# Batch-pipelined transformer layer with self-attention, cross-attention and GELU feed-forward

A Trainium2 kernel in raw Bass, and a series of changes to it. Each change is traced through the code, then its result is given.

The kernel runs 32 batches through a software pipeline. Each turn works on six batches at once, in the stages L, N, A, B, T and F, whose offsets are in `PHASE`. The tensor engine does the projections, transposes, scores and weighted sums; the scalar engine does the copies, exponentials and GELU; the vector engine does the statistics, maxima, rotations and most low halves of split operands; the Pool engine does the powers, the residual copies and the low halves of the GELU output, and the sync queue moves data. Every engine runs its own `body` in program order and meets the others only through semaphores, which `Event.at` turns into counts per batch. Shared tiles and PSUM banks are passed on in the order of lists such as `bank_uses` and `t_use`: a new user waits for the event of the entry in front of it for the same bank or slot.

## The inputs

The reference program's inputs, by name, type and shape:

~~~text
x: float32 [32, 256, 256]
cond_1024: float32 [32, 256]
ctx_1024: float32 [32, 77, 256]
L0_xcond_ln1_w: float32 [512, 256]
L0_xcond_ln1_b: float32 [512]
L0_xcond_ln2_w: float32 [512, 256]
L0_xcond_ln2_b: float32 [512]
L0_xcond_ln3_w: float32 [512, 256]
L0_xcond_ln3_b: float32 [512]
L0_xcond_qkv_w: float32 [768, 256]
L0_xcond_sa_out_w: float32 [256, 256]
L0_xcond_q_w: float32 [256, 256]
L0_xcond_k_w: float32 [256, 256]
L0_xcond_v_w: float32 [256, 256]
L0_xcond_ca_out_w: float32 [256, 256]
L0_xcond_ffn_w1: float32 [1024, 256]
L0_xcond_ffn_b1: float32 [1024]
L0_xcond_ffn_w2: float32 [256, 1024]
L0_xcond_ffn_b2: float32 [256]
~~~

## The kernel

This version passes the check below. Parts that the changes do not touch are left out, as marked.

~~~python
from contextlib import ExitStack
import concourse.bass as bass
from concourse import mybir
B, L, D, H, DH, DFF, LC = 32, 256, 256, 16, 16, 1024, 77
P = 128
NT = L // P
NC = D // P
NF = DFF // P
NPAIR = H // 2
SROW = P // 2
NS = 3 * DH
NSM = NS + 2
VW = 32
GRP = P // VW
NG = H // GRP
LCE = LC + LC % 2
EPS = 1e-5
SCALE = 1.0 / DH ** 0.5
A_STACKS = NPAIR
B_STACKS = NPAIR // 2 + 2
A_MAX, B_MAX = NT * NPAIR, NT * NPAIR // 2
A_EXP, B_EXP = H, H // 2
NSLOT = 8
PHASE = {"L": 2, "N": 1, "A": 0, "B": -1, "T": -2, "F": -3}
FIRST_LOOP, END_LOOP = 4, B - 2
# ... lines 26 to 39 left out
    def at(self, batch, k=None):
        if batch.reg is None and batch.off > B - 1:
            batch, k = Batch(None, B - 1), None
        v = batch.times(self.per * self.inc, self.inc * (self.per if k is None else k))
        return self.held if isinstance(v, int) and v <= 0 else (self.sem, v)
# ... lines 45 to 78 left out
def layer_kernel(nc, x, ctx, cond_t, rope, wqkv, wsa, wq, wkv, wca, w1, w2, lnw, lnb, b1, b2, out):
    f32, f32r = mybir.dt.float32, mybir.dt.float32r
    ALU, ACT, AX = mybir.AluOpType, mybir.ActivationFunctionType, mybir.AxisListType
    x_d = x.rearrange("b (t p) d -> b p t d", p=P)
    out_d = out.rearrange("b (t p) d -> b p t d", p=P)
    with ExitStack() as es:
        def sb(name, shape, dt=f32):
            return es.enter_context(nc.sbuf_tensor(name, shape, dt))
        def sem(name):
            return es.enter_context(nc.semaphore(name))
        def event(name, per, inc=1):
            return Event(sem(name), per, inc, HELD)
        names = [("qkv", NC * 3 * D, wqkv), ("sa", NC * D, wsa), ("q", NC * D, wq), ("kv", NC * 2 * D, wkv),
                 ("w1", NC * DFF, w1), ("w2", NF * D, w2), ("ca", NC * D, wca)]
        w_at, total = {}, 0
        for n, cols, _ in names:
            w_at[n] = (total, cols)
            total += cols
        w_hi, w_lo = sb("w_hi", [P, total], f32r), sb("w_lo", [P, total], f32r)
        def weight(name, chunks):
            a, cols = w_at[name]
            return (w_hi[:, a:a + cols].rearrange("p (c n) -> p c n", c=chunks),
                    w_lo[:, a:a + cols].rearrange("p (c n) -> p c n", c=chunks))
        ident, ident_r = sb("ident", [P, P]), sb("ident_r", [P, P], f32r)
        rope_t = sb("rope_t", [P, NT, 3, 8])
        gb = sb("gb", [P, 3, 4, B])
        lnb_t = sb("lnb_t", [P, 12])
        b1_t, b2_t = sb("b1_t", [P, NF]), sb("b2_t", [P, D])
        minus_half = sb("minus_half", [P, NT])
        fence = {s: sb(f"fence_{s}", [P, 1]) for s in "ABC"}
        act_fence = sb("act_fence", [P, 1])
        pool_fence = sb("pool_fence", [P, 32])
        cond_s = sb("cond_s", [P, NC, B])
        x_in, xa, xt, xc = (sb(n, [P, NT, D]) for n in ("x_in", "xa", "xt", "xc"))
        ctx_in = sb("ctx_in", [LC, D])
        xn = {"A": sb("xn_A", [P, NT, D]), "B": sb("xn_BC", [P, NT, D])}
        xn["C"] = xn["B"]
        stats = {s: sb(f"stats_{s}", [P, NT, 6]) for s in "ABC"}
        mv = {s: sb(f"mv_{s}", [P, NT, 2]) for s in "ABC"}
        ve = {s: sb(f"ve_{s}", [P, NT]) for s in "ABC"}
        rstd = {s: sb(f"rstd_{s}", [P, NT]) for s in "ABC"}
        t_f = sb("t_f", [P, NC, L])
        t_hi = {s: sb(f"t_hi_{s}", [P, NC, L], f32r) for s in "ABC"}
        t_lo = {s: sb(f"t_lo_{s}", [P, NC, L], f32r) for s in "ABC"}
        c_hi, c_lo = sb("c_hi", [P, NC, LC], f32r), sb("c_lo", [P, NC, LC], f32r)
        rot_c = sb("rot_c", [P, NT, 2 * D])
        rot_s = sb("rot_s", [P, 2 * D])
        rk_c, rk_s = sb("rk_c", [LC, D]), sb("rk_s", [LC, D])
        q_nat = sb("q_nat", [P, NT, H, SROW], f32r)
        k_nat = sb("k_nat", [P, NT, H, SROW], f32r)
        q_st = {s: sb(f"q_st_{s}", [P, NPAIR, L], f32r) for s in "AB"}
        k_st_a = sb("k_st_a", [P, NPAIR, L], f32r)
        k_st_b = sb("k_st_b", [P, NPAIR, 2, P], f32r)
        v_a = sb("v_a", [P, NT, H, VW])
        v_b = sb("v_b", [LC, H, VW])
        mx = {s: sb(f"mx_{s}", [P, NT, H]) for s in "AB"}
        nm = {s: sb(f"nm_{s}", [P, NT, 2, 2, NPAIR], f32r) for s in "AB"}
        m_rows_t = sb("m_rows_t", [4 * H, L], f32r)
        m_t = {"A": m_rows_t[0:2 * H, :], "B": m_rows_t[2 * H:4 * H, :]}
# ... lines 138 to 145 left out
        for name in ("gen", "maxs", "exps", "pvs"):
            pair = es.enter_context(nc.psum_tensor(name, [P, 2 * 512], f32))
# ... lines 148 to 152 left out
        HELD = (w_hi_ready, 1)
        x_loaded, ctx_loaded, out_stored = (event(n, 1, 16) for n in ("x_loaded", "ctx_loaded", "out_stored"))
        xa_loaded, xt_copied, xc_made = event("xa_loaded", 1, 16), event("xt_copied", 1), event("xc_made", 1)
        def per_layer(what, stages, per, inc=1):
            return {s: event(f"{s}_{what}", per[s] if isinstance(per, dict) else per, inc) for s in stages}
        stat_done, mv_done, var_done = (per_layer(n, "ABC", k) for n, k in (("stat", NT), ("mv", NT), ("var", 1)))
        rstd_done, xn_done, ln_t = (per_layer(n, "ABC", k) for n, k in (("rstd", 1), ("xn", NT), ("lnT", 1)))
        t_done, thi_done, tlo_done = (per_layer(n, "ABC", k) for n, k in (("t", NC), ("thi", 1), ("tlo", 1)))
        ctx_t, ctx_hi, ctx_lo = event("ctx_t", 1), event("ctx_hi", 1), event("ctx_lo", 1)
        a_proj, b_kv, b_q = event("a_proj", NT + 1), event("b_kv", 1), event("b_q", 1)
        v_ready = per_layer("v", "AB", 1)
        TILES = {"A": NT, "B": NT + 1}
        cos_done, sin_done = (per_layer(n, "AB", TILES) for n in ("cos", "sin"))
        rot_done = per_layer("rot", "AB", {s: 2 * n for s, n in TILES.items()})
        PIECES = {"A": 2 * NT, "B": NT + 1}
        nhi_done = per_layer("nhi", "AB", PIECES)
        nlo_done = per_layer("nlo", "AB", PIECES)
        STACKS, MAXES, EXPS = ({"A": a, "B": b} for a, b in ((A_STACKS, B_STACKS), (A_MAX, B_MAX), (A_EXP, B_EXP)))
        st_t = per_layer("stT", "AB", STACKS)
        qst_done = per_layer("qst", "AB", NPAIR // 2)
        kst_done = per_layer("kst", "AB", NPAIR // 2)
        score, mx_done = per_layer("score", "AB", MAXES), per_layer("mx", "AB", MAXES)
        nmhi_done, nm_done = per_layer("nmhi", "AB", NT), per_layer("nm", "AB", NT)
        m_tr, m_copied, m_rows = (per_layer(n, "AB", 1) for n in ("mT", "mcopy", "mrows"))
        m_rows = {s: Event(e.sem, 2, 16, HELD) for s, e in m_rows.items()}
        shifted, p_done = per_layer("shifted", "AB", EXPS), per_layer("p", "AB", EXPS)
        pv, o_copied = per_layer("pv", "AB", NG), per_layer("ocopy", "AB", 2)
        o_nat, rden_done, on_done = (per_layer(n, "AB", NT) for n in ("onat", "rden", "on"))
        o_tr, ohi_done, olo_done = (per_layer(n, "AB", 1) for n in ("oT", "ohi", "olo"))
        proj_out = per_layer("proj", "ABC", 1)
        res_done = per_layer("res", "ABC", 1)
        table_loaded = event("table_loaded", 2)
        f1, gelu_done = event("f1", NF // 2), event("gelu", NF)
        hhi_done, hlo_done = event("hhi", NF // 2), event("hlo", NF // 2)
        bank_uses = [("Fout", ("gen", 0), res_done["C"], 1),
                     ("BlnT", ("gen", 1), t_done["B"], NC),
                     ("NlnT", ("gen", 1), t_done["A"], NC),
                     ("Bkv", ("gen", 1), v_ready["B"], 1)]
        for k in range(NPAIR // 2):
            bank_uses += [(f"Aqst{k}", ("exps", 0), qst_done["A"], k + 1),
                          (f"Akst{k}", ("exps", 1), kst_done["A"], k + 1)]
        bank_uses += [(f"Ascore{k}", ("maxs", k % 2), mx_done["A"], k + 1) for k in range(A_MAX)]
        bank_uses += [(f"Tshift{k}", ("exps", k % 2), p_done["B"], k + 1) for k in range(B_EXP)]
        bank_uses += [(f"Tpv{k}", ("pvs", k), o_copied["B"], k + 1) for k in range(2)]
        bank_uses += [("AmT", ("maxs", 0), m_copied["A"], 1),
                      ("Ton0", ("exps", 0), on_done["B"], 1), ("Ton1", ("exps", 1), on_done["B"], 2),
                      ("Bq", ("pvs", 0), sin_done["B"], NT + 1),
                      ("ToT", ("maxs", 1), olo_done["B"], 1),
                      ("Tout", ("maxs", 0), res_done["B"], 1)]
        bank_uses += [(f"Ashift{k}", ("exps", k % 2), p_done["A"], k + 1) for k in range(A_EXP)]
        bank_uses += [("Apv0", ("pvs", 0), o_copied["A"], 1)]
        bank_uses += [("Nqk0", ("gen", 1), sin_done["A"], 1)]
        b_stack_banks = (("gen", 0), ("pvs", 1))
        bank_uses += [(f"Bkst{k}", b_stack_banks[k % 2], kst_done["B"], 2 * k + 2) for k in range(2)]
        bank_uses += [(f"Bqst{k}", b_stack_banks[k % 2], qst_done["B"], k + 1) for k in range(NPAIR // 2)]
        bank_uses += [("ActxT", ("maxs", 1), ctx_lo, 1)]
        bank_uses += [(f"Bscore{k}", ("maxs", k % 2), mx_done["B"], k + 1) for k in range(B_MAX)]
        bank_uses += [("Apv1", ("pvs", 1), o_copied["A"], 2),
                      ("TlnT", ("gen", 0), t_done["C"], NC),
                      ("Nqk1", ("gen", 0), sin_done["A"], 2),
                      ("BmT", ("maxs", 0), m_copied["B"], 1)]
        bank_uses += [(f"Tf{k}", ("maxs", 1 - k % 2), gelu_done, 2 * k + 2) for k in range(NF // 2)]
        bank_uses += [("Aon0", ("exps", 0), on_done["A"], 1), ("Aon1", ("exps", 1), on_done["A"], 2),
                      ("AoT", ("exps", 0), olo_done["A"], 1),
                      ("Aout", ("exps", 1), res_done["A"], 1),
                      ("Nv", ("gen", 1), v_ready["A"], 1)]
        bank_of = {name: where for name, where, _, _ in bank_uses}
        def bank(name):
            return psum[bank_of[name]]
        def halves(t):
            return t[:].rearrange("p c n -> p (c n)")
        block = es.enter_context(nc.Block())
        @block.sync
        def _(sp):
# ... lines 227 to 229 left out
            for k, t in enumerate((rot_c, o_st, h_f)):
                const(t[:].rearrange("p a b -> p (a b)").rearrange("p (c n) -> p c n", c=NC),
                      lnw[k].rearrange("(c p) n -> p c n", p=P))
            const(lnb_t[:], lnb)
# ... lines 234 to 243 left out
            def max_rows(bt, s):
                sp.wait_ge(*m_copied[s].at(bt))
                for par in range(2):
                    row, r0 = SROW * par + NS, 2 * par * NPAIR
                    sp.dma_start(q_st[s][row:row + 2, :, :].bitcast(f32),
                                 m_t[s][r0:r0 + 2 * NPAIR, :].bitcast(f32)).then_inc(m_rows[s].sem, 16)
            @of_batch
            def load_input(bt):
# ... lines 252 to 254 left out
            def store(bt):
                sp.wait_ge(*res_done["C"].at(bt))
                sp.dma_start(out_d[bt.times(1)], xc[:]).then_inc(out_stored.sem, 16)
            @of_batch
            def load(bt):
# ... lines 260 to 263 left out
            def body(L_, N, A, B_, T, F):
                load_input(L_)
                max_rows(A, "A")
                store(F)
                load(A)
                max_rows(B_, "B")
# ... lines 270 to 272 left out
        def _(pool):
# ... lines 274 to 276 left out
            g.memset(ident[:], 0.0).then_inc(pool_zeroed, 1)
            g.memset(minus_half[:], -0.5).then_inc(const_ready, 1)
            g.memset(v_a_ht[:, :, DH:VW], 0.0).then_inc(pool_zeroed, 1)
            g.memset(v_b[:, :, DH:VW], 0.0).then_inc(pool_zeroed, 1)
# ... lines 281 to 298 left out
            def power(bt, s):
                pool.wait_ge(*var_done[s].at(bt))
                pool.wait_ge(*xn_done[s].at(bt + -1))
                g.tensor_tensor(rstd[s][:], ve[s][:], minus_half[:], ALU.pow).then_inc(rstd_done[s].sem, 1)
            @of_batch
            def residual_and_bias(bt):
                pool.wait_ge(*xn_done["C"].at(bt))
                pool.wait_ge(*out_stored.at(bt + -1))
                g.tensor_tensor(xc[:], xt[:], b2_t[:, None, :].to_broadcast([P, NT, D]), ALU.add)\
                    .then_inc(xc_made.sem, 1)
            @of_batch
            def move_residual(bt):
                pool.wait_ge(*xn_done["B"].at(bt))
                pool.wait_ge(*xc_made.at(bt + -1))
                g.tensor_tensor(pool_fence[:, 0:1], minus_half[:, 0:1], minus_half[:, 0:1], ALU.mult)
                g.tensor_copy(xt[:], xa[:]).then_inc(xt_copied.sem, 1)
# ... lines 315 to 321 left out
            def body(L_, N, A, B_, T, F):
                power(T, "C")
                power(L_, "A")
                residual_and_bias(T)
                move_residual(B_)
                gelu_low(T, 0)
                gelu_low(T, 1)
                power(A, "B")
                gelu_low(T, 2)
                gelu_low(T, 3)
            run_turns(pool, [], body)
        @block.scalar
        def _(act):
            s_ = nc.scalar
            t_use = Reuse(HELD, [("B", 0, tlo_done["B"], 1), ("N", 0, tlo_done["A"], 1), ("T", 0, tlo_done["C"], 1)])
            p_use = Reuse(HELD, [(f"T{k}", k, pv["B"], k // 2 + 1) for k in range(B_EXP)]
                          + [(f"A{h}", h % NSLOT, pv["A"], h // GRP + 1) for h in range(A_EXP)])
            o_use = Reuse(HELD, [(f"T{k}", k, o_nat["B"], NT) for k in range(2)]
                          + [(f"A{k}", k, o_nat["A"], NT) for k in range(2)])
            oh_use = Reuse(HELD, [("T", 0, proj_out["B"], 1), ("A", 0, proj_out["A"], 1)])
            nat_use = Reuse(HELD, [("B", 0, st_t["B"], B_STACKS), ("N", 0, st_t["A"], A_STACKS)])
            h_use = Reuse(HELD, [(f"T{k}", k % 2, hlo_done, k + 1) for k in range(NF // 2)])
            def column(ln, c, bt):
                return gb[:, ln, c, bt.off:bt.off + 1] if bt.reg is None else gb[:, ln, c, bass.ds(bt.times(1), 1)]
            @of_batch
            def load_table(bt, k, function):
                act.wait_ge(*table_loaded.at(bt, k))
                s_.activation(act_fence[:], minus_half[:, 0:1], function).then_inc(table_loaded.sem, 1)
            @of_batch
            def modulate(bt, phase, s):
                ln = "ABC".index(s)
                act.wait_ge(*ln_t[s].at(bt))
                act.wait_ge(*t_use.before(phase, bt))
                for c in range(NC):
                    s_.activation(t_f[:, c, :], bank(phase + "lnT")[:, c * L:(c + 1) * L], ACT.Identity,
                                  scale=column(ln, c, bt), bias=column(ln, NC + c, bt)).then_inc(t_done[s].sem, 1)
            @of_batch
            def context_high(bt):
                act.wait_ge(*ctx_t.at(bt))
                act.wait_ge(*b_kv.at(bt + -1))
                s_.activation(halves(c_hi), bank("ActxT")[:, 0:NC * LC], ACT.Copy).then_inc(ctx_hi.sem, 1)
            @of_batch
            def values_self(bt):
                act.wait_ge(*a_proj.at(bt, NT + 1))
                act.wait_ge(*pv["A"].at(bt + -1))
                s_.activation(v_a[:].rearrange("p t h w -> p (t h) w")[:, :, 0:DH],
                              bank("Nv").rearrange("p (a d) -> p a d", d=DH), ACT.Copy).then_inc(v_ready["A"].sem, 1)
            @of_batch
            def values_cross(bt):
                act.wait_ge(*b_kv.at(bt))
                act.wait_ge(*sin_done["B"].at(bt, 1))
                act.wait_ge(*pv["B"].at(bt + -1))
                s_.activation(v_b[:, :, 0:DH], bank("Bkv")[0:LC, D:2 * D].rearrange("p (h d) -> p h d", d=DH),
                              ACT.Copy).then_inc(v_ready["B"].sem, 1)
            def stack_high(s, src, dst, blocks):
                out_ = dst[:, :, 0:NS].rearrange("p h (b d) -> p h b d", d=DH)[:, :, blocks, :]
                s_.activation(out_, src.rearrange("p (h d) -> p h d", d=DH)[:, :, None, :]
                              .to_broadcast([out_.shape[0], H, 2, DH]), ACT.Copy).then_inc(nhi_done[s].sem, 1)
            @of_batch
# ... lines 381 to 386 left out
            @of_batch
            def stack_high_cross(bt, k):
                act.wait_ge(*rot_done["B"].at(bt, 2 * k + 2))
                if k == 0:
                    act.wait_ge(*nat_use.before("B", bt))
                    stack_high("B", rk_c[:, :], k_nat[0:LC, 0], slice(0, 2))
                else:
                    stack_high("B", rot_c[:, k - 1, 0:D], q_nat[:, k - 1], slice(0, 3, 2))
            @of_batch
            def stacks_self(bt, k):
                act.wait_ge(*st_t["A"].at(bt, 2 * k + 1))
                if k == 0:
                    act.wait_ge(*shifted["A"].at(bt + -1))
                s_.activation(q_st["A"][:, 2 * k:2 * k + 2, :], bank(f"Aqst{k}").rearrange("p (a n) -> p a n", a=2),
                              ACT.Copy).then_inc(qst_done["A"].sem, 1)
                act.wait_ge(*st_t["A"].at(bt, 2 * k + 2))
                s_.activation(k_st_a[:, 2 * k:2 * k + 2, :], bank(f"Akst{k}").rearrange("p (a n) -> p a n", a=2),
                              ACT.Copy).then_inc(kst_done["A"].sem, 1)
            @of_batch
            def stack_q_cross(bt, k):
                act.wait_ge(*st_t["B"].at(bt, 2 + k + 1))
                if k == 0:
                    act.wait_ge(*shifted["B"].at(bt + -1))
                s_.activation(q_st["B"][:, 2 * k:2 * k + 2, :], bank(f"Bqst{k}").rearrange("p (a n) -> p a n", a=2),
                              ACT.Copy).then_inc(qst_done["B"].sem, 1)
            @of_batch
            def max_rows(bt, s):
                act.wait_ge(*m_tr[s].at(bt))
                act.wait_ge(*m_rows[s].at(bt + -1))
                s_.activation(m_t[s], bank(s + "mT")[0:2 * H, 0:L], ACT.Copy).then_inc(m_copied[s].sem, 1)
            @of_batch
            def exps(bt, phase, s, k, rows):
                act.wait_ge(*shifted[s].at(bt, k + 1))
                act.wait_ge(*p_use.before(f"{phase}{k}", bt))
                s_.activation(probs[0:rows, k % NSLOT, :], bank(f"{phase}shift{k}")[0:rows, :], ACT.Exp,
                              scale=SCALE).then_inc(p_done[s].sem, 1)
            @of_batch
            def outputs(bt, phase, s, k):
                act.wait_ge(*pv[s].at(bt, 2 * k + 2))
                act.wait_ge(*o_use.before(f"{phase}{k}", bt))
                s_.activation(o_st[:, k, :], bank(f"{phase}pv{k}"), ACT.Copy).then_inc(o_copied[s].sem, 1)
            @of_batch
            def output_high(bt, phase, s):
                act.wait_ge(*o_tr[s].at(bt))
                act.wait_ge(*oh_use.before(phase, bt))
                s_.activation(halves(o_hi), bank(phase + "oT"), ACT.Copy).then_inc(ohi_done[s].sem, 1)
            @of_batch
            def gelu(bt, k):
                act.wait_ge(*f1.at(bt, k + 1))
                act.wait_ge(*h_use.before(f"T{k}", bt))
                for j in range(2):
                    s_.activation(h_f[:, k % 2, j * L:(j + 1) * L], bank(f"Tf{k}")[:, j * L:(j + 1) * L],
                                  ACT.Gelu, bias=b1_t[:, 2 * k + j:2 * k + j + 1]).then_inc(gelu_done.sem, 1)
            act.wait_ge(gb_ready, 12)
            act.wait_ge(const_ready, 5)
            act.wait_ge(w_lo_ready, len(names))
            def body(L_, N, A, B_, T, F):
                stacks_self(A, 0)
                stacks_self(A, 1)
                load_table(T, 0, ACT.Exp)
                stacks_self(A, 2)
                modulate(B_, "B", "B")
                stacks_self(A, 3)
                exps(T, "T", "B", 0, LC)
                exps(T, "T", "B", 1, LC)
                exps(T, "T", "B", 2, LC)
                exps(T, "T", "B", 3, LC)
                modulate(N, "N", "A")
                exps(T, "T", "B", 4, LC)
                exps(T, "T", "B", 5, LC)
                outputs(T, "T", "B", 0)
                exps(T, "T", "B", 6, LC)
                exps(T, "T", "B", 7, LC)
                outputs(T, "T", "B", 1)
                max_rows(A, "A")
                stack_high_cross(B_, 0)
                values_cross(B_)
                stack_high_cross(B_, 1)
                output_high(T, "T", "B")
                stack_high_cross(B_, 2)
                for h in range(A_EXP):
                    exps(A, "A", "A", h, P)
                    if 6 <= h < 10:
                        stack_q_cross(B_, h - 6)
                    if h == 9:
                        context_high(A)
                    if h == 11:
                        outputs(A, "A", "A", 0)
                    if h == 12:
                        modulate(T, "T", "C")
                load_table(T, 1, ACT.Gelu)
                outputs(A, "A", "A", 1)
                max_rows(B_, "B")
                gelu(T, 0)
                stacks_high_self(N, 0)
                gelu(T, 1)
                output_high(A, "A", "A")
                stacks_high_self(N, 1)
                gelu(T, 2)
                values_self(N)
                gelu(T, 3)
            run_turns(act, [t_use, p_use, o_use, oh_use, h_use, nat_use], body)
        @block.vector
        def _(dve):
            v = nc.vector
            for k, (n, cols, _) in enumerate(names):
# ... lines 493 to 496 left out
                if k == 0:
                    dve.wait_ge(gb_product, 1)
                    for m in range(12):
                        v.tensor_scalar(gb[:, m // 4, m % 4, :], psum["gen", 0][:, m * B:(m + 1) * B],
                                        lnb_t[:, m:m + 1], 1.0 if m % 4 < NC else 0.0, ALU.add, ALU.add)\
                            .then_inc(gb_ready, 1)
            dve.wait_ge(gb_ready, 12)
# ... lines 504 to 512 left out
            @of_batch
            def split_norm(bt, s):
                dve.wait_ge(*t_done[s].at(bt))
                dve.wait_ge(*norm_used[s].at(bt + -1))
                v.tensor_copy(t_hi[s][:], t_f[:]).then_inc(thi_done[s].sem, 1)
                dve.wait_ge(*thi_done[s].at(bt))
                v.tensor_tensor(t_lo[s][:], t_f[:], t_hi[s][:].bitcast(f32), ALU.subtract)\
                    .then_inc(tlo_done[s].sem, 1)
# ... lines 521 to 526 left out
            def rotation(s, bt, k, src, cos_out, sin_out, t, rows):
# ... lines 528 to 533 left out
                v.tensor_tensor(cv, sv, cosv, ALU.mult).then_inc(cos_done[s].sem, 1)
                v.tensor_tensor(ov, sv, sinv, ALU.mult).then_inc(sin_done[s].sem, 1)
                dve.wait_ge(*sin_done[s].at(bt, k + 1))
                for half in range(2):
                    v.tensor_tensor(cv[:, :, half, :], cv[:, :, half, :], ov[:, :, 1 - half, :], ALU.add)\
# ... lines 539 to 550 left out
            def rotate_cross_q(bt, t):
                if t == 0:
                    dve.wait_ge(*b_q.at(bt))
                dve.wait_ge(*rot_use.before(f"B{t}", bt))
                dve.wait_ge(*rots_use.before(f"B{t}", bt))
                rotation("B", bt, t + 1, bank("Bq")[:, t * D:(t + 1) * D], rot_c[:, t, 0:D], rot_s[:, 0:D], t, P)
# ... lines 557 to 566 left out
            @of_batch
            def stack_low_cross(bt, k):
                if k == 0:
                    dve.wait_ge(*nat_use.before("B", bt))
                    stack_low("B", bt, 0, rk_c[:, :], k_nat[0:LC, 0], 2)
                else:
                    stack_low("B", bt, k, rot_c[:, k - 1, 0:D], q_nat[:, k - 1], 1)
            @of_batch
            def stack_k_cross(bt, k):
                dve.wait_ge(*st_t["B"].at(bt, k + 1))
                if k == 0:
                    dve.wait_ge(*shifted["B"].at(bt + -1))
                for par in range(2):
                    r = slice(SROW * par, SROW * (par + 1))
                    v.tensor_copy(k_st_b[r, 4 * k:4 * k + 4, par, 0:LC],
                                  bank(f"Bkst{k}")[r, :].rearrange("p (a n) -> p a n", a=4)[:, :, 0:LC])\
                        .then_inc(kst_done["B"].sem, 1)
            @of_batch
            def statistics(bt, s, src, ready):
                dve.wait_ge(*ready.at(bt))
                for t in range(NT):
                    v.bn_stats(stats[s][:, t, :], src[:, t, :]).then_inc(stat_done[s].sem, 1)
            @of_batch
            def variance(bt, s):
                dve.wait_ge(*stat_done[s].at(bt))
                v.memset(fence[s][:], 0.0)
                for t in range(NT):
                    v.bn_aggr(mv[s][:, t, :], stats[s][:, t, :]).then_inc(mv_done[s].sem, 1)
                dve.wait_ge(*mv_done[s].at(bt))
                dve.wait_ge(*rstd_done[s].at(bt + -1))
                v.tensor_scalar(ve[s][:], mv[s][:, :, 1], EPS, None, ALU.add).then_inc(var_done[s].sem, 1)
            @of_batch
            def normalise(bt, phase, s, src):
                dve.wait_ge(*rstd_done[s].at(bt))
                dve.wait_ge(*xn_use.before(phase, bt))
                for t in range(NT):
                    v.tensor_scalar(xn[s][:, t, :], src[:, t, :], mv[s][:, t, 0:1], rstd[s][:, t:t + 1],
                                    ALU.subtract, ALU.mult).then_inc(xn_done[s].sem, 1)
            @of_batch
            def maxima_self(bt, k):
                t, pair, par = k // NPAIR, 2 * (k % NPAIR // 2), k % 2
                dve.wait_ge(*score["A"].at(bt, k + 1))
                if k == 0:
                    dve.wait_ge(*nm_done["A"].at(bt + -1))
                v.reduce_max(mx["A"][:, t, :].rearrange("p (a q) -> p q a", q=2)[:, par, pair:pair + 2],
                             bank(f"Ascore{k}").rearrange("p (a n) -> p a n", a=2), AX.X).then_inc(mx_done["A"].sem, 1)
# ... lines 613 to 622 left out
            def negate(bt, s, t):
                dve.wait_ge(*mx_done[s].at(bt, (t + 1) * MAXES[s] // NT))
                if t == 0:
                    dve.wait_ge(*m_tr[s].at(bt + -1))
                mv_ = mx[s][:, t, :].rearrange("p (a q) -> p q a", q=2)
                v.tensor_scalar(nm[s][:, t, :, 0, :], mv_, -1.0, None, ALU.mult).then_inc(nmhi_done[s].sem, 1)
                dve.wait_ge(*nmhi_done[s].at(bt, t + 1))
                v.scalar_tensor_tensor(out=nm[s][:, t, :, 1, :], in0=mv_, scalar=-1.0,
                                       in1=nm[s][:, t, :, 0, :].bitcast(f32), op0=ALU.mult,
                                       op1=ALU.subtract).then_inc(nm_done[s].sem, 1)
            @of_batch
            def divide(bt, phase, s, t):
                dve.wait_ge(*o_nat[s].at(bt, t + 1))
                src = bank(f"{phase}on{t}").rearrange("p (h w) -> p h w", w=VW)
                if t == 0:
                    dve.wait_ge(*on_use.before(phase, bt))
                v.reciprocal(rden[:, t, :], src[:, :, DH]).then_inc(rden_done[s].sem, 1)
                dve.wait_ge(*rden_done[s].at(bt, t + 1))
                v.tensor_tensor(o_n[:, t, :].rearrange("p (h d) -> p h d", d=DH), src[:, :, 0:DH],
                                rden[:, t, :, None].to_broadcast([P, H, DH]), ALU.mult).then_inc(on_done[s].sem, 1)
            @of_batch
            def output_low(bt, phase, s):
                dve.wait_ge(*ohi_done[s].at(bt))
                dve.wait_ge(*ol_use.before(phase, bt))
                v.tensor_tensor(halves(o_lo), bank(phase + "oT"), halves(o_hi).bitcast(f32), ALU.subtract)\
                    .then_inc(olo_done[s].sem, 1)
            @of_batch
            def residual(bt, phase, s, acc, there):
                dve.wait_ge(*proj_out[s].at(bt))
                dve.wait_ge(*there.at(bt))
                v.tensor_tensor(halves(acc), bank(phase + "out"), halves(acc), ALU.add).then_inc(res_done[s].sem, 1)
            @of_batch
            def gelu_high(bt, k):
                dve.wait_ge(*gelu_done.at(bt, 2 * k + 2))
                if k == 0:
                    dve.wait_ge(*proj_out["C"].at(bt + -1))
                v.tensor_copy(h_hi[:, 2 * k:2 * k + 2, :],
                              h_f[:, k % 2, :].rearrange("p (c n) -> p c n", c=2)).then_inc(hhi_done.sem, 1)
            def body(L_, N, A, B_, T, F):
                for k in range(A_MAX):
                    maxima_self(A, k)
                    if k == 5:
                        split_norm(B_, "B")
                    if k == 12:
                        split_norm(N, "A")
                    if k == NPAIR - 1:
                        negate(A, "A", 0)
                negate(A, "A", 1)
                rotate_cross_k(B_)
                divide(T, "T", "B", 0)
                divide(T, "T", "B", 1)
                rotate_cross_q(B_, 0)
                rotate_cross_q(B_, 1)
                output_low(T, "T", "B")
                for k in range(NT + 1):
                    stack_low_cross(B_, k)
                residual(T, "T", "B", xt, xt_copied)
                statistics(T, "C", xt, res_done["B"])
                variance(T, "C")
                residual(F, "F", "C", xc, xc_made)
                normalise(T, "T", "C", xt)
                stack_k_cross(B_, 0)
                stack_k_cross(B_, 1)
                statistics(L_, "A", x_in, x_loaded)
                variance(L_, "A")
                context_low(A)
                normalise(L_, "L", "A", x_in)
                for k in range(B_MAX):
                    maxima_cross(B_, k)
                    if k % (NPAIR // 2) == NPAIR // 2 - 1:
                        negate(B_, "B", k // (NPAIR // 2))
                split_norm(T, "C")
                rotate_self(N, 0)
                divide(A, "A", "A", 0)
                divide(A, "A", "A", 1)
                rotate_self(N, 1)
                gelu_high(T, 0)
                stacks_low_self(N, 0)
                output_low(A, "A", "A")
                gelu_high(T, 1)
                stacks_low_self(N, 1)
                residual(A, "A", "A", xa, xa_loaded)
                statistics(A, "B", xa, res_done["A"])
                variance(A, "B")
                gelu_high(T, 2)
                normalise(A, "A", "B", xa)
                gelu_high(T, 3)
            run_turns(dve, [rot_use, rots_use, on_use, ol_use, xn_use, nat_use], body)
        @block.tensor
        def _(pe):
# ... lines 713 to 732 left out
            def norm_transpose(bt, phase, s):
                pe.wait_ge(*xn_done[s].at(bt))
                o = fill(phase + "lnT", bt)
                for c in range(NC):
                    for t in range(NT):
                        last = tr(o[:, c * L + t * P:c * L + (t + 1) * P], xn[s][:, t, c * P:(c + 1) * P], ident[:])
                last.then_inc(ln_t[s].sem, 1)
# ... lines 740 to 746 left out
            @of_batch
            def project_qk(bt, t):
                if t == 0:
                    pe.wait_ge(*tlo_done["A"].at(bt))
                o = fill(f"Nqk{t}", bt)
                split_product(o, three(t_hi["A"], t_lo["A"], wqkv_, slice(t * P, (t + 1) * P), slice(0, 2 * D)))\
                    .then_inc(a_proj.sem, 1)
# ... lines 754 to 773 left out
            @of_batch
            def stacks_self(bt, k):
                if k == 0:
                    pe.wait_ge(*nlo_done["A"].at(bt))
                for name, nat_ in (("Aqst", q_nat), ("Akst", k_nat)):
                    o = fill(f"{name}{k}", bt)
                    stack_transposes(o, [(a * L + t * P, pair_of(nat_, t, 2 * k + a), P)
                                         for a in range(2) for t in range(NT)]).then_inc(st_t["A"].sem, 1)
            @of_batch
            def stacks_cross_q(bt, k):
                if k == 0:
                    pe.wait_ge(*nlo_done["B"].at(bt))
                o = fill(f"Bqst{k}", bt)
                stack_transposes(o, [(a * L + t * P, pair_of(q_nat, t, 2 * k + a), P)
                                     for a in range(2) for t in range(NT)]).then_inc(st_t["B"].sem, 1)
            @of_batch
            def stacks_cross_k(bt, k):
                if k == 0:
                    pe.wait_ge(*nlo_done["B"].at(bt, 1))
                o = fill(f"Bkst{k}", bt)
                stack_transposes(o, [(a * P, pair_of(k_nat, 0, 4 * k + a, LCE), LCE) for a in range(4)])\
                    .then_inc(st_t["B"].sem, 1)
# ... lines 796 to 804 left out
            def scores_self(bt, k):
                t, pair, par = k // NPAIR, 2 * (k % NPAIR // 2), k % 2
                if t == 0 and par == 0:
                    pe.wait_ge(*qst_done["A"].at(bt, k // 2 + 1))
                    pe.wait_ge(*kst_done["A"].at(bt, k // 2 + 1))
                o = fill(f"Ascore{k}", bt)
                r = slice(SROW * par, SROW * par + NS)
                for j in range(2):
                    last = mm(o[:, j * L:(j + 1) * L], q_st["A"][r, pair + j, t * P:(t + 1) * P],
                              k_st_a[r, pair + j, :], start=True, stop=True)
                last.then_inc(score["A"].sem, 1)
            @of_batch
            def scores_cross(bt, k):
                t, c = k // (NPAIR // 2), k % (NPAIR // 2)
                if t == 0:
                    pe.wait_ge(*qst_done["B"].at(bt, k + 1))
                    pe.wait_ge(*kst_done["B"].at(bt, 2 * (k // 2) + 2))
                o = fill(f"Bscore{k}", bt)
                for j in range(2):
                    last = mm(o[:, j * L:(j + 1) * L], q_st["B"][:, 2 * c + j, t * P:(t + 1) * P],
                              k_st_b[:, 2 * c + j].rearrange("p q n -> p (q n)"), start=True, stop=True)
                last.then_inc(score["B"].sem, 1)
# ... lines 827 to 846 left out
            def weighted(bt, phase, s, g_):
                pe.wait_ge(*p_done[s].at(bt, (g_ + 1) * EXPS[s] // NG))
                if g_ == 0:
                    pe.wait_ge(*v_ready[s].at(bt))
                name = f"{phase}pv{g_ // 2}"
                o = (fill(name, bt) if g_ % 2 == 0 else bank(name))[:, (g_ % 2) * L:(g_ % 2 + 1) * L]
                for t in range(NT if s == "A" else 1):
                    for j in range(GRP):
                        h = GRP * g_ + j
                        if s == "A":
                            l, r = v_a[:, t, h, :], probs[:, h % NSLOT, t * L:(t + 1) * L]
                        else:
                            l, r = v_b[:, h, :], probs[0:LC, h // 2, (h % 2) * L:(h % 2 + 1) * L]
                        last = mm(o[VW * j:VW * (j + 1), :], l, r, start=(t == 0),
                                  stop=(s == "B" or t == NT - 1))
                last.then_inc(pv[s].sem, 1)
            @of_batch
            def output_natural(bt, phase, s):
                pe.wait_ge(*o_copied[s].at(bt))
                for t in range(NT):
                    o = fill(f"{phase}on{t}", bt)
# ... lines 868 to 896 left out
            @of_batch
            def feed_forward_out(bt, part):
                o = fill("Fout", bt) if part == 0 else bank("Fout")
                per_tile = A_MAX // NT
                t, f = part // per_tile, part % per_tile
                if t == 0 and f % 2 == 0:
                    pe.wait_ge(*hlo_done.at(bt, f // 2 + 1))
                for n, (h_, w_) in enumerate(((h_hi, w2_[0]), (h_lo, w2_[0]), (h_hi, w2_[1]))):
                    last = mm(o[:, t * D:(t + 1) * D], h_[:, f, t * P:(t + 1) * P], w_[:, f, :],
                              start=(f == 0 and n == 0), stop=(f == NF - 1 and n == 2))
                if part == A_MAX - 1:
                    last.then_inc(proj_out["C"].sem, 1)
            pe.wait_ge(ld_const, 8 * 16)
            for m in range(12):
                w = (rot_c, o_st, h_f)[m // 4][:].rearrange("p a b -> p (a b)").rearrange("p (c n) -> p c n", c=NC)
                for c in range(NC):
                    last = mm(psum["gen", 0][:, m * B:(m + 1) * B], w[:, c, (m % 4) * P:(m % 4 + 1) * P],
                              cond_s[:, c, :], start=(c == 0), stop=(c == NC - 1))
            last.then_inc(gb_product, 1)
            pe.wait_ge(gb_ready, 12)
            pe.wait_ge(const_ready, 5)
            pe.wait_ge(w_lo_ready, len(names))
            def body(L_, N, A, B_, T, F):
                stacks_self(A, 0)
                feed_forward_out(F, 0)
                feed_forward_out(F, 1)
                feed_forward_out(F, 2)
                stacks_self(A, 1)
                for k in range(A_MAX):
                    scores_self(A, k)
                    if k < 5:
                        feed_forward_out(F, k + 3)
                    if k == 1:
                        stacks_self(A, 2)
                        norm_transpose(B_, "B", "B")
                    if k == 3:
                        stacks_self(A, 3)
                    if 5 <= k < 5 + B_EXP:
                        shifted_cross(T, k - 5)
                    if k == 9:
                        norm_transpose(N, "N", "A")
                    if k >= 8 and k % 2 == 0:
                        weighted(T, "T", "B", (k - 8) // 2)
                    if k == 15:
                        project_context(B_)
                feed_forward_out(F, 8)
                max_transpose(A, "A")
                output_natural(T, "T", "B")
                project_q(B_)
                output_transpose(T, "T", "B")
                for part in range(9, 14):
                    feed_forward_out(F, part)
                for h in range(A_EXP):
                    shifted_self(A, h)
                    if h == 1:
                        feed_forward_out(F, 14)
                        feed_forward_out(F, 15)
                        output_product(T, "T", "B")
                    if h % GRP == 1 and h > GRP:
                        weighted(A, "A", "A", h // GRP - 1)
                    if h == 3:
                        project_qk(N, 0)
                    if h == 4:
                        stacks_cross_k(B_, 0)
                        stacks_cross_k(B_, 1)
                    if 6 <= h < 10:
                        stacks_cross_q(B_, h - 6)
                    if h == 7:
                        context_transpose(A)
                    if 10 <= h < 14:
                        scores_cross(B_, 2 * (h - 10))
                        scores_cross(B_, 2 * (h - 10) + 1)
                    if h == 10:
                        norm_transpose(T, "T", "C")
                    if h == 15:
                        project_qk(N, 1)
                weighted(A, "A", "A", NG - 1)
                max_transpose(B_, "B")
                hidden(T, 0)
                output_natural(A, "A", "A")
                hidden(T, 1)
                output_transpose(A, "A", "A")
                project_v(N)
                hidden(T, 2)
                output_product(A, "A", "A")
                hidden(T, 3)
            run_turns(pe, [bank_use], body)
_OUT = ((B, L, D), "float32")
def kernel(**inputs):
# ... lines 986 to 1005 left out
    for name, a in arrays.items():
        a = np.ascontiguousarray(a)
        host[f"in_{name}"] = a
        args.append(nc.dram_tensor(f"in_{name}", a.shape, mybir.dt.from_np(a.dtype), kind="ExternalInput").ap())
    args.append(nc.dram_tensor("out_x", _OUT[0], mybir.dt.float32, kind="ExternalOutput").ap())
# ... lines 1011 to 1014 left out
~~~

## The check

Each version is built for the chip and then run in the instruction-level simulator with its race detector on. The run must end, and the outputs must be finite and agree with the reference within bounds. A version can fail by a data race (a PSUM bank conflict among them), a semaphore race, a deadlock, NaN or inf, wrong values, a read of memory that it has not written, or a refusal by the build. The simulator fills memory that was never written with NaN and refuses most reads of bytes that still belong to an earlier tile.

## Change 1, to the kernel above

~~~diff
--- before.py
+++ after.py
@@ -106,7 +106,6 @@
         b1_t, b2_t = sb("b1_t", [P, NF]), sb("b2_t", [P, D])
         minus_half = sb("minus_half", [P, NT])
         fence = {s: sb(f"fence_{s}", [P, 1]) for s in "ABC"}
-        act_fence = sb("act_fence", [P, 1])
         pool_fence = sb("pool_fence", [P, 32])
         cond_s = sb("cond_s", [P, NC, B])
         x_in, xa, xt, xc = (sb(n, [P, NT, D]) for n in ("x_in", "xa", "xt", "xc"))
@@ -344,10 +343,6 @@
             def column(ln, c, bt):
                 return gb[:, ln, c, bt.off:bt.off + 1] if bt.reg is None else gb[:, ln, c, bass.ds(bt.times(1), 1)]
             @of_batch
-            def load_table(bt, k, function):
-                act.wait_ge(*table_loaded.at(bt, k))
-                s_.activation(act_fence[:], minus_half[:, 0:1], function).then_inc(table_loaded.sem, 1)
-            @of_batch
             def modulate(bt, phase, s):
                 ln = "ABC".index(s)
                 act.wait_ge(*ln_t[s].at(bt))
@@ -443,7 +438,6 @@
             def body(L_, N, A, B_, T, F):
                 stacks_self(A, 0)
                 stacks_self(A, 1)
-                load_table(T, 0, ACT.Exp)
                 stacks_self(A, 2)
                 modulate(B_, "B", "B")
                 stacks_self(A, 3)
@@ -463,18 +457,18 @@
                 values_cross(B_)
                 stack_high_cross(B_, 1)
                 output_high(T, "T", "B")
-                stack_high_cross(B_, 2)
                 for h in range(A_EXP):
                     exps(A, "A", "A", h, P)
-                    if 6 <= h < 10:
-                        stack_q_cross(B_, h - 6)
+                    if h == 2:
+                        stack_high_cross(B_, 2)
+                    if 5 <= h < 9:
+                        stack_q_cross(B_, h - 5)
                     if h == 9:
                         context_high(A)
                     if h == 11:
                         outputs(A, "A", "A", 0)
                     if h == 12:
                         modulate(T, "T", "C")
-                load_table(T, 1, ACT.Gelu)
                 outputs(A, "A", "A", 1)
                 max_rows(B_, "B")
                 gelu(T, 0)
@@ -663,8 +657,6 @@
                     maxima_self(A, k)
                     if k == 5:
                         split_norm(B_, "B")
-                    if k == 12:
-                        split_norm(N, "A")
                     if k == NPAIR - 1:
                         negate(A, "A", 0)
                 negate(A, "A", 1)
@@ -672,14 +664,16 @@
                 divide(T, "T", "B", 0)
                 divide(T, "T", "B", 1)
                 rotate_cross_q(B_, 0)
+                output_low(T, "T", "B")
                 rotate_cross_q(B_, 1)
-                output_low(T, "T", "B")
-                for k in range(NT + 1):
-                    stack_low_cross(B_, k)
+                stack_low_cross(B_, 0)
                 residual(T, "T", "B", xt, xt_copied)
+                residual(F, "F", "C", xc, xc_made)
+                stack_low_cross(B_, 1)
                 statistics(T, "C", xt, res_done["B"])
+                stack_low_cross(B_, 2)
                 variance(T, "C")
-                residual(F, "F", "C", xc, xc_made)
+                split_norm(N, "A")
                 normalise(T, "T", "C", xt)
                 stack_k_cross(B_, 0)
                 stack_k_cross(B_, 1)
@@ -919,13 +913,12 @@
             def body(L_, N, A, B_, T, F):
                 stacks_self(A, 0)
                 feed_forward_out(F, 0)
+                stacks_self(A, 1)
                 feed_forward_out(F, 1)
-                feed_forward_out(F, 2)
-                stacks_self(A, 1)
                 for k in range(A_MAX):
                     scores_self(A, k)
                     if k < 5:
-                        feed_forward_out(F, k + 3)
+                        feed_forward_out(F, k + 2)
                     if k == 1:
                         stacks_self(A, 2)
                         norm_transpose(B_, "B", "B")
@@ -937,8 +930,9 @@
                         norm_transpose(N, "N", "A")
                     if k >= 8 and k % 2 == 0:
                         weighted(T, "T", "B", (k - 8) // 2)
-                    if k == 15:
+                    if k == 13:
                         project_context(B_)
+                feed_forward_out(F, 7)
                 feed_forward_out(F, 8)
                 max_transpose(A, "A")
                 output_natural(T, "T", "B")
@@ -954,20 +948,20 @@
                         output_product(T, "T", "B")
                     if h % GRP == 1 and h > GRP:
                         weighted(A, "A", "A", h // GRP - 1)
-                    if h == 3:
-                        project_qk(N, 0)
                     if h == 4:
                         stacks_cross_k(B_, 0)
                         stacks_cross_k(B_, 1)
-                    if 6 <= h < 10:
-                        stacks_cross_q(B_, h - 6)
+                    if 5 <= h < 9:
+                        stacks_cross_q(B_, h - 5)
                     if h == 7:
                         context_transpose(A)
-                    if 10 <= h < 14:
-                        scores_cross(B_, 2 * (h - 10))
-                        scores_cross(B_, 2 * (h - 10) + 1)
+                    if 9 <= h < 13:
+                        scores_cross(B_, 2 * (h - 9))
+                        scores_cross(B_, 2 * (h - 9) + 1)
                     if h == 10:
                         norm_transpose(T, "T", "C")
+                    if h == 13:
+                        project_qk(N, 0)
                     if h == 15:
                         project_qk(N, 1)
                 weighted(A, "A", "A", NG - 1)
~~~

The change removes `load_table` and `act_fence`, and reorders calls in the scalar, vector and tensor bodies, including `stack_high_cross(B_, 2)`, `split_norm(N, "A")`, `project_qk(N, 0)` and the `feed_forward_out` parts. Two things are to be checked: whether the waits linking `stack_high_cross(B_, 2)`, `stack_low_cross`, `output_product` and `stacks_cross_q` form no cycle, and whether `t_f` keeps batch `N` until the later `split_norm` reads it.

On the vector queue `output_low(T, "T", "B")` follows `rotate_cross_q(B_, 0)`, which brings `rot_done["B"]` to 4, the count that `stack_high_cross(B_, 1)` needs ahead of `output_high`. The tensor body then passes `output_product` at `h == 1` and issues `shifted_self(A, 2)`. That releases `exps` step 2 and `stack_high_cross(B_, 2)`, whose count of 6 comes from `rotate_cross_q(B_, 1)`. The residuals in front of `stack_low_cross(B_, 2)` need `proj_out["B"]` and `proj_out["C"]`, both from `h == 1`. `stacks_cross_q` waits for three `nlo_done["B"]` only at `h == 5`, so the waits form no cycle.

`t_f` is one tile, and `t_use` lists B, N, T. `modulate(T, "T", "C")` at `h == 12` waits for the entry before T, `tlo_done["A"]`, which `split_norm(N, "A")` increments with its second read. `split_norm` needs two `t_done["A"]`, from a `modulate` ahead of the A loop, and stands behind work settled by step 2. Batch N therefore stays until it is read.

Parts run 0, 1, 2 to 6, 7, 8, 9 to 13, 14, 15, each once. `gen` 1 is still filled in its listed order: `Bkv` at `k == 13`, `Nqk0` at step 13, `Nv` after the loop. `Bscore1`, now at step 9, waits for `ctx_lo`; `context_high(A)` follows `exps` step 9, whose `shifted_self(A, 9)` is issued first in that tensor step.

Verdict: it passes the check.

Result: the version passed the check.

## Change 2, on top of change 1

~~~diff
--- before.py
+++ after.py
@@ -180,7 +180,6 @@
         o_tr, ohi_done, olo_done = (per_layer(n, "AB", 1) for n in ("oT", "ohi", "olo"))
         proj_out = per_layer("proj", "ABC", 1)
         res_done = per_layer("res", "ABC", 1)
-        table_loaded = event("table_loaded", 2)
         f1, gelu_done = event("f1", NF // 2), event("gelu", NF)
         hhi_done, hlo_done = event("hhi", NF // 2), event("hlo", NF // 2)
         bank_uses = [("Fout", ("gen", 0), res_done["C"], 1),
@@ -199,16 +198,13 @@
                       ("ToT", ("maxs", 1), olo_done["B"], 1),
                       ("Tout", ("maxs", 0), res_done["B"], 1)]
         bank_uses += [(f"Ashift{k}", ("exps", k % 2), p_done["A"], k + 1) for k in range(A_EXP)]
-        bank_uses += [("Apv0", ("pvs", 0), o_copied["A"], 1)]
-        bank_uses += [("Nqk0", ("gen", 1), sin_done["A"], 1)]
-        b_stack_banks = (("gen", 0), ("pvs", 1))
-        bank_uses += [(f"Bkst{k}", b_stack_banks[k % 2], kst_done["B"], 2 * k + 2) for k in range(2)]
-        bank_uses += [(f"Bqst{k}", b_stack_banks[k % 2], qst_done["B"], k + 1) for k in range(NPAIR // 2)]
+        bank_uses += [(f"Apv{k}", ("pvs", k), o_copied["A"], k + 1) for k in range(2)]
+        bank_uses += [(f"Bkst{k}", ("gen", k % 2), kst_done["B"], 2 * k + 2) for k in range(2)]
+        bank_uses += [(f"Bqst{k}", ("gen", k % 2), qst_done["B"], k + 1) for k in range(NPAIR // 2)]
         bank_uses += [("ActxT", ("maxs", 1), ctx_lo, 1)]
         bank_uses += [(f"Bscore{k}", ("maxs", k % 2), mx_done["B"], k + 1) for k in range(B_MAX)]
-        bank_uses += [("Apv1", ("pvs", 1), o_copied["A"], 2),
-                      ("TlnT", ("gen", 0), t_done["C"], NC),
-                      ("Nqk1", ("gen", 0), sin_done["A"], 2),
+        bank_uses += [("TlnT", ("gen", 0), t_done["C"], NC),
+                      ("Nqk0", ("gen", 1), sin_done["A"], 1), ("Nqk1", ("gen", 0), sin_done["A"], 2),
                       ("BmT", ("maxs", 0), m_copied["B"], 1)]
         bank_uses += [(f"Tf{k}", ("maxs", 1 - k % 2), gelu_done, 2 * k + 2) for k in range(NF // 2)]
         bank_uses += [("Aon0", ("exps", 0), on_done["A"], 1), ("Aon1", ("exps", 1), on_done["A"], 2),
@@ -657,6 +653,8 @@
                     maxima_self(A, k)
                     if k == 5:
                         split_norm(B_, "B")
+                    if k == 12:
+                        split_norm(N, "A")
                     if k == NPAIR - 1:
                         negate(A, "A", 0)
                 negate(A, "A", 1)
@@ -664,16 +662,14 @@
                 divide(T, "T", "B", 0)
                 divide(T, "T", "B", 1)
                 rotate_cross_q(B_, 0)
+                rotate_cross_q(B_, 1)
                 output_low(T, "T", "B")
-                rotate_cross_q(B_, 1)
-                stack_low_cross(B_, 0)
+                for k in range(NT + 1):
+                    stack_low_cross(B_, k)
                 residual(T, "T", "B", xt, xt_copied)
+                statistics(T, "C", xt, res_done["B"])
+                variance(T, "C")
                 residual(F, "F", "C", xc, xc_made)
-                stack_low_cross(B_, 1)
-                statistics(T, "C", xt, res_done["B"])
-                stack_low_cross(B_, 2)
-                variance(T, "C")
-                split_norm(N, "A")
                 normalise(T, "T", "C", xt)
                 stack_k_cross(B_, 0)
                 stack_k_cross(B_, 1)
~~~

The change drops `table_loaded`, moves `Bkst` and `Bqst` to the two `gen` banks, lists `Nqk0` after them, and restores the earlier vector order. Two things are to be checked: whether the `bank_uses` order for `gen` 0 and 1 matches the order of the tensor body's fills, and whether `stack_low_cross(B_, 2)`, now ahead of both residuals, can receive `nhi_done["B"]` without a circular wait.

For `gen` 0 the list now reads `Fout`, `Bkst0`, `Bqst0`, `Bqst2`, `TlnT`, `Nqk1`. The tensor body fills them at part 0 and then at steps 4, 5, 7, 10 and 15. For `gen` 1 it reads `BlnT`, `NlnT`, `Bkv`, `Bkst1`, `Bqst1`, `Bqst3`, `Nqk0`, `Nv`; the fills come at `k` 1, 9 and 13, at steps 4, 6, 8 and 13, and after the loop. `Bkst1` waits for `v_ready["B"]`, and `values_cross` itself first waits for `sin_done["B"]`, so the key rotation has read `Bkv` too. `Nqk0` waits for a `qst_done["B"]` of 4, given at scalar step 8. Both orders match.

`stack_low_cross(B_, 2)` needs the third `nhi_done["B"]`, from `stack_high_cross(B_, 2)` at scalar step 2, behind `exps` step 2. That needs `shifted_self(A, 2)`, which follows `output_product` at step 1. Its operands come from `output_high`, ahead of the scalar loop, and `output_low`, ahead of the `stack_low_cross` calls. The tensor body first needs `res_done["C"]` for `Bkst0` at step 4, so the chain never returns to a residual.

Verdict: it passes the check.

Result: the version passed the check.

## Change 3, to the kernel above

~~~diff
--- before.py
+++ after.py
@@ -954,20 +954,20 @@
                         output_product(T, "T", "B")
                     if h % GRP == 1 and h > GRP:
                         weighted(A, "A", "A", h // GRP - 1)
-                    if h == 3:
-                        project_qk(N, 0)
                     if h == 4:
                         stacks_cross_k(B_, 0)
                         stacks_cross_k(B_, 1)
-                    if 6 <= h < 10:
-                        stacks_cross_q(B_, h - 6)
+                    if 5 <= h < 9:
+                        stacks_cross_q(B_, h - 5)
                     if h == 7:
                         context_transpose(A)
-                    if 10 <= h < 14:
-                        scores_cross(B_, 2 * (h - 10))
-                        scores_cross(B_, 2 * (h - 10) + 1)
+                    if 9 <= h < 13:
+                        scores_cross(B_, 2 * (h - 9))
+                        scores_cross(B_, 2 * (h - 9) + 1)
                     if h == 10:
                         norm_transpose(T, "T", "C")
+                    if h == 13:
+                        project_qk(N, 0)
                     if h == 15:
                         project_qk(N, 1)
                 weighted(A, "A", "A", NG - 1)
~~~

The change moves `stacks_cross_q` and `scores_cross` one step earlier in the tensor body's `A_EXP` loop and `project_qk(N, 0)` from step 3 to step 13. Two things are to be checked: whether `scores_cross(B_, 1)` at step 9 can obtain `ctx_lo` and `qst_done["B"]` without a circular wait, and whether fills of `gen` 0, `gen` 1 and `pvs` 1 still follow `bank_uses`.

`Bscore1` uses `maxs` 1, and the entry in front of it is `ActxT`, so `scores_cross(B_, 1)` at step 9 waits for `ctx_lo`. `context_transpose(A)` stands at step 7. `context_high(A)` stands at scalar step 9, behind `exps` step 9, whose `shifted_self(A, 9)` is issued first in the same tensor step, and behind `stack_q_cross(B_, 3)`. That call needs an `st_t["B"]` of 6, and the sixth increment now comes at step 8. `context_low(A)` on the vector queue stands behind the residuals (tensor step 1) and `stack_k_cross` (step 4). `qst_done["B"]` must be 2, and scalar step 7 supplies it. Nothing in the chain needs tensor work past step 9's first call.

For `gen` 1 the list has `Bkv`, `Nqk0`, `Nv`, and the fills come at `k == 15`, step 13 and after the loop. For `gen` 0 it has `Bkst0`, `Bqst0`, `Bqst2`, `TlnT`, `Nqk1`, filled at steps 4, 5, 7, 10, 15. For `pvs` 1 it has `Bkst1`, `Bqst1`, `Bqst3`, `Apv1`, filled at steps 4, 6, 8, 13. Each fill waits on a use already issued.

Verdict: it passes the check.

Result: the version passed the check.

## Change 4, on top of change 2

~~~diff
--- before.py
+++ after.py
@@ -653,8 +653,6 @@
                     maxima_self(A, k)
                     if k == 5:
                         split_norm(B_, "B")
-                    if k == 12:
-                        split_norm(N, "A")
                     if k == NPAIR - 1:
                         negate(A, "A", 0)
                 negate(A, "A", 1)
@@ -662,14 +660,16 @@
                 divide(T, "T", "B", 0)
                 divide(T, "T", "B", 1)
                 rotate_cross_q(B_, 0)
+                output_low(T, "T", "B")
                 rotate_cross_q(B_, 1)
-                output_low(T, "T", "B")
-                for k in range(NT + 1):
-                    stack_low_cross(B_, k)
+                stack_low_cross(B_, 0)
                 residual(T, "T", "B", xt, xt_copied)
+                residual(F, "F", "C", xc, xc_made)
+                stack_low_cross(B_, 1)
                 statistics(T, "C", xt, res_done["B"])
+                stack_low_cross(B_, 2)
                 variance(T, "C")
-                residual(F, "F", "C", xc, xc_made)
+                split_norm(N, "A")
                 normalise(T, "T", "C", xt)
                 stack_k_cross(B_, 0)
                 stack_k_cross(B_, 1)
@@ -914,7 +914,7 @@
                 for k in range(A_MAX):
                     scores_self(A, k)
                     if k < 5:
-                        feed_forward_out(F, k + 2)
+                        feed_forward_out(F, k + 3)
                     if k == 1:
                         stacks_self(A, 2)
                         norm_transpose(B_, "B", "B")
@@ -926,9 +926,8 @@
                         norm_transpose(N, "N", "A")
                     if k >= 8 and k % 2 == 0:
                         weighted(T, "T", "B", (k - 8) // 2)
-                    if k == 13:
+                    if k == 15:
                         project_context(B_)
-                feed_forward_out(F, 7)
                 feed_forward_out(F, 8)
                 max_transpose(A, "A")
                 output_natural(T, "T", "B")
~~~

The change moves `split_norm(N, "A")`, `output_low` and both residuals in the vector body, and in the tensor body shifts the loop's `feed_forward_out` index, drops one call and delays `project_context`. Two things are to be checked: whether every `feed_forward_out` part from 0 to 15 is issued exactly once, and whether `tlo_done["A"]` arrives for `modulate(T, "T", "C")` and `project_qk(N, 0)` without a circular wait.

The calls before the loop issue parts 0 and 1. With `k + 3` the loop issues 3 to 7, and 8 to 15 follow. Part 2 is never issued. It has `t` = 0 and `f` = 2, so it carried `pe.wait_ge(*hlo_done.at(bt, f // 2 + 1))` for a count of 2. Part 3 has an odd `f` and no wait, yet reads `h_hi[:, 3, 0:128]`. `gelu_high(T, 1)` wrote `h_hi[:, 2:4, :]` a turn earlier, and part 0's wait for 1 covers only `gelu_high(T, 0)`.

In a full turn `stacks_self(A, 0)` also waits on `nlo_done["A"]`, whose vector work stands behind `gelu_high(T, 1)`. When F holds batch 29, A would be 32, past `B - 1` = 31, and that cover is gone. The read of `h_hi` is then unordered against the write.

`tlo_done["A"]` holds: `split_norm(N, "A")` needs tensor steps up to 2, while its waiters stand at 12 and 13. The missing part also leaves `f` = 2 out of the sum for tile 0, but outputs are compared only after the run, and the race stops it.

Verdict: it fails with a data race.

Result: the version failed with a data race.

~~~text
RaceCondition: Single-core race (core 0)
READ(h_hi) without proper synchronization with prior op WRITE(h_hi) which is DVE instruction #3484, but this READ is only synchronized with DVE instructions through #3483.
Prior Instruction I-3466 : DVE TensorCopy wait:S[gelu]>=236 out=[dt.float32r@h_hi_set+512:[[2048, 128], [1, 512]]] in=[dt.float32@h_f_set+512:[[1024, 128], [1, 512]]]  update:S[hhi]++1
Current Instruction I-7088 :  PE Matmult out=[dt.float32@gen_set:[[1024, 128], [1, 256]]] in=[dt.float32r@w_hi_set+6400:[[8192, 128], [1, 256]], dt.float32r@h_hi_set+768:[[2048, 128], [1, 128]]] start_tensor_calc=False stop_tensor_calc=False tile_size=(128, 128) tile_position=(0, 0) 
~~~

## Change 5, to the kernel above

~~~diff
--- before.py
+++ after.py
@@ -181,7 +181,6 @@
         o_tr, ohi_done, olo_done = (per_layer(n, "AB", 1) for n in ("oT", "ohi", "olo"))
         proj_out = per_layer("proj", "ABC", 1)
         res_done = per_layer("res", "ABC", 1)
-        table_loaded = event("table_loaded", 2)
         f1, gelu_done = event("f1", NF // 2), event("gelu", NF)
         hhi_done, hlo_done = event("hhi", NF // 2), event("hlo", NF // 2)
         bank_uses = [("Fout", ("gen", 0), res_done["C"], 1),
@@ -343,10 +342,8 @@
             h_use = Reuse(HELD, [(f"T{k}", k % 2, hlo_done, k + 1) for k in range(NF // 2)])
             def column(ln, c, bt):
                 return gb[:, ln, c, bt.off:bt.off + 1] if bt.reg is None else gb[:, ln, c, bass.ds(bt.times(1), 1)]
-            @of_batch
-            def load_table(bt, k, function):
-                act.wait_ge(*table_loaded.at(bt, k))
-                s_.activation(act_fence[:], minus_half[:, 0:1], function).then_inc(table_loaded.sem, 1)
+            def load_table(function):
+                s_.activation(act_fence[:], minus_half[:, 0:1], function)
             @of_batch
             def modulate(bt, phase, s):
                 ln = "ABC".index(s)
@@ -443,7 +440,7 @@
             def body(L_, N, A, B_, T, F):
                 stacks_self(A, 0)
                 stacks_self(A, 1)
-                load_table(T, 0, ACT.Exp)
+                load_table(ACT.Exp)
                 stacks_self(A, 2)
                 modulate(B_, "B", "B")
                 stacks_self(A, 3)
@@ -474,7 +471,7 @@
                         outputs(A, "A", "A", 0)
                     if h == 12:
                         modulate(T, "T", "C")
-                load_table(T, 1, ACT.Gelu)
+                load_table(ACT.Gelu)
                 outputs(A, "A", "A", 1)
                 max_rows(B_, "B")
                 gelu(T, 0)
~~~

The change removes `table_loaded` and makes `load_table` a plain function that activates into `act_fence` on every turn, with no wait, increment or batch argument. Two things are to be checked: whether successive writes of `act_fence` are ordered for the race detector without `table_loaded`, and whether `minus_half` is written before any `load_table` reads it, including on turns where batch `T` is out of range.

The old `load_table` waited for `table_loaded.at(bt, k)` and incremented it, so the Gelu write of `act_fence` waited for the Exp write's completion. The new body is one bare `s_.activation(act_fence[:], minus_half[:, 0:1], function)`, with no wait and no increment. It takes no batch, so both calls are issued on every turn. On the opening turn `PHASE` gives a batch to L alone, and all scalar calls between `load_table(ACT.Exp)` and `load_table(ACT.Gelu)` take N, A, `B_` or T. The two activations then stand next to each other and write the same column of `act_fence`, with no semaphore between them. Between two activations on the scalar engine, queue order alone is not an ordering for the detector, so the second write races with the first.

`minus_half` is set by `g.memset(minus_half[:], -0.5).then_inc(const_ready, 1)`, and `act.wait_ge(const_ready, 5)` stands ahead of `run_turns`, so that wait precedes every turn, T in range or not.

No printed line reads `act_fence`, so no output shown depends on the value written; the check's rule on unordered writes is what breaks.

Verdict: it fails with a data race.

Result: the version failed with a data race.

~~~text
RaceCondition: Single-core race (core 0)
WRITE(act_fence) without proper synchronization with prior op WRITE(act_fence) which is Activation instruction #1, but this WRITE is only synchronized with Activation instructions through #0.
Prior Instruction I-455 : ACT Activation wait:S[w_lo_ready]>=7 out=[dt.float32@act_fence_set:[[1, 128], [1, 1]]] in=[dt.float32@minus_half_set:[[2, 128], [1, 1]], 0, 1, 0] func=ActivationFunctionType.Exp 
Current Instruction I-456 : ACT Activation out=[dt.float32@act_fence_set:[[1, 128], [1, 1]]] in=[dt.float32@minus_half_set:[[2, 128], [1, 1]], 0, 1, 0] func=ActivationFunctionType.Gelu 
~~~

## Change 6, on top of change 2

~~~diff
--- before.py
+++ after.py
@@ -653,8 +653,6 @@
                     maxima_self(A, k)
                     if k == 5:
                         split_norm(B_, "B")
-                    if k == 12:
-                        split_norm(N, "A")
                     if k == NPAIR - 1:
                         negate(A, "A", 0)
                 negate(A, "A", 1)
@@ -662,14 +660,16 @@
                 divide(T, "T", "B", 0)
                 divide(T, "T", "B", 1)
                 rotate_cross_q(B_, 0)
+                output_low(T, "T", "B")
                 rotate_cross_q(B_, 1)
-                output_low(T, "T", "B")
-                for k in range(NT + 1):
-                    stack_low_cross(B_, k)
+                stack_low_cross(B_, 0)
                 residual(T, "T", "B", xt, xt_copied)
+                residual(F, "F", "C", xc, xc_made)
+                stack_low_cross(B_, 1)
                 statistics(T, "C", xt, res_done["B"])
+                stack_low_cross(B_, 2)
                 variance(T, "C")
-                residual(F, "F", "C", xc, xc_made)
+                split_norm(N, "A")
                 normalise(T, "T", "C", xt)
                 stack_k_cross(B_, 0)
                 stack_k_cross(B_, 1)
@@ -909,8 +909,9 @@
             def body(L_, N, A, B_, T, F):
                 stacks_self(A, 0)
                 feed_forward_out(F, 0)
+                feed_forward_out(F, 1)
+                feed_forward_out(F, 2)
                 stacks_self(A, 1)
-                feed_forward_out(F, 1)
                 for k in range(A_MAX):
                     scores_self(A, k)
                     if k < 5:
~~~

The change reorders the vector body around `split_norm(N, "A")`, `output_low` and the residuals, and places `feed_forward_out(F, 1)` and `feed_forward_out(F, 2)` before `stacks_self(A, 1)` in the tensor body. Two things are to be checked: whether `split_norm(N, "A")` still reads `t_f` before `modulate(T, "T", "C")` overwrites it, and whether each `feed_forward_out` part adds into `Fout` exactly once.

`t_use` lists B, N, T, so `modulate(T, "T", "C")` at scalar step 12 waits for `tlo_done["A"]`. `split_norm(N, "A")` gives that increment with the subtraction, its second read of `t_f`. In front of it on the vector queue stand the residuals, which need tensor step 1, and `stack_low_cross(B_, 2)`, which needs scalar step 2. The read comes before the overwrite, and without a circle.

Before the loop the tensor body now issues parts 0, 1 and 2. The loop still has `feed_forward_out(F, k + 2)` for `k` 0 to 4, which is 2 to 6; 7, 8, 9 to 13, 14 and 15 follow. That makes 17 calls for 16 parts, with part 2 twice. It has `t` = 0 and `f` = 2, and `start=(f == 0 and n == 0)` is false. The Trainium skill's page "PSUM — Partial Sum Buffer" states that such a matmul adds where the written bit is set, and part 0 has set it. All three products of hidden channels 256 to 383 are added twice into columns 0 to 255 of `Fout`. The repeated `hlo_done` wait is met, so nothing races. `residual(F, "F", "C", xc, xc_made)` carries the excess into the first 128 tokens of every batch.

Verdict: it gives wrong values.

Result: the version gave wrong values.

~~~text
output 0 (32, 256, 256): relative error 3.379e-02 (under 2e-2 is asked for); farthest at (1, 102, 55): -0.23554621636867523 for 0.035358965396881104
~~~

## Change 7, on top of change 2

~~~diff
--- before.py
+++ after.py
@@ -106,6 +106,7 @@
         b1_t, b2_t = sb("b1_t", [P, NF]), sb("b2_t", [P, D])
         minus_half = sb("minus_half", [P, NT])
         fence = {s: sb(f"fence_{s}", [P, 1]) for s in "ABC"}
+        act_fence = sb("act_fence", [P, 1])
         pool_fence = sb("pool_fence", [P, 32])
         cond_s = sb("cond_s", [P, NC, B])
         x_in, xa, xt, xc = (sb(n, [P, NT, D]) for n in ("x_in", "xa", "xt", "xc"))
@@ -653,8 +654,6 @@
                     maxima_self(A, k)
                     if k == 5:
                         split_norm(B_, "B")
-                    if k == 12:
-                        split_norm(N, "A")
                     if k == NPAIR - 1:
                         negate(A, "A", 0)
                 negate(A, "A", 1)
@@ -662,14 +661,16 @@
                 divide(T, "T", "B", 0)
                 divide(T, "T", "B", 1)
                 rotate_cross_q(B_, 0)
+                output_low(T, "T", "B")
                 rotate_cross_q(B_, 1)
-                output_low(T, "T", "B")
-                for k in range(NT + 1):
-                    stack_low_cross(B_, k)
+                stack_low_cross(B_, 0)
                 residual(T, "T", "B", xt, xt_copied)
+                residual(F, "F", "C", xc, xc_made)
+                stack_low_cross(B_, 1)
                 statistics(T, "C", xt, res_done["B"])
+                stack_low_cross(B_, 2)
                 variance(T, "C")
-                residual(F, "F", "C", xc, xc_made)
+                split_norm(N, "A")
                 normalise(T, "T", "C", xt)
                 stack_k_cross(B_, 0)
                 stack_k_cross(B_, 1)
~~~

The change allocates `act_fence` again and, in the vector body, moves `split_norm(N, "A")` after `variance(T, "C")`, `output_low` earlier, and interleaves `stack_low_cross` with the residuals. Two things are to be checked: whether `tlo_done["A"]` still reaches `modulate(T, "T", "C")` and `project_qk(N, 0)` without a circular wait, and whether both residuals can finish before `stacks_cross_k` and `stacks_cross_q` need `res_done["C"]` and `nlo_done["B"]`.

`split_norm(N, "A")` needs two `t_done["A"]`, from `modulate(N, "N", "A")` ahead of the scalar A loop. In front of it on the vector queue, `stack_low_cross(B_, 2)` needs scalar step 2, which needs `shifted_self(A, 2)`, and the residuals need tensor step 1. Its `tlo_done["A"]` is waited for at scalar step 12 and, in `project_qk(N, 0)`, at tensor step 13. `norm_transpose(T, "T", "C")` at step 10 needs `normalise(T, "T", "C")`, just behind `split_norm`. No wait in front of `split_norm` reaches past step 2, so the count arrives.

`proj_out["C"]` is incremented by part `A_MAX - 1` = 15 and `proj_out["B"]` by `output_product`, both at step 1. `xt_copied` for T and `xc_made` for F come from Pool work of the turn before. Between steps 1 and 4 the tensor body issues only `shifted_self`, released by `exps` steps 0 to 2. `Bkst0` at step 4 therefore gets `res_done["C"]`, and `stacks_cross_q` at step 5 gets its three `nlo_done["B"]`.

`act_fence` is only an allocation here; no instruction is added with it.

Verdict: it passes the check.

Result: the version passed the check.
